# A change to a kernel

A Trainium2 kernel in raw Bass. Each change is traced through the code before it is run; then its result is given, and at the end why.

## The inputs

From the reference program:

~~~python
kernel_name = 'mk_adaln_d2_jaxref_r8_1da97c'
~~~

The reference program's inputs, by name, type and shape:

~~~text
L0_attn_x: float32 [8, 256, 128]
L0_attn_Wq: float32 [128, 128]
L0_attn_bq: float32 [128]
L0_attn_Wk: float32 [128, 128]
L0_attn_bk: float32 [128]
L0_attn_Wv: float32 [128, 128]
L0_attn_bv: float32 [128]
L0_attn_Wo: float32 [128, 128]
L0_attn_bo: float32 [128]
L0_ffn_router_w: float32 [16, 128]
L0_ffn_gate_up_proj: float32 [16, 128, 256]
L0_ffn_down_proj: float32 [16, 128, 128]
L0_ffn_shared_gate_w: float32 [512, 128]
L0_ffn_shared_up_w: float32 [512, 128]
L0_ffn_shared_down_w: float32 [128, 512]
L0_c: float32 [8, 128]
L0_wmod: float32 [128, 768]
L1_attn_W_Q: float32 [128, 128]
L1_attn_W_K: float32 [128, 128]
L1_attn_W_V: float32 [128, 128]
L1_attn_W_O: float32 [128, 128]
L1_ffn_w_gate: float32 [352, 128]
L1_ffn_w_up: float32 [352, 128]
L1_ffn_w_down: float32 [128, 352]
L1_c: float32 [8, 128]
L1_wmod: float32 [128, 768]
~~~

## The kernel

This version passes the check below. Parts that the changes do not touch are left out, as marked.

~~~python
from contextlib import ExitStack
import concourse.bass as bass
from concourse import mybir
ALU = mybir.AluOpType
ACT = mybir.ActivationFunctionType
AX_X = mybir.AxisListType.X
F32 = mybir.dt.float32
BF16 = mybir.dt.bfloat16
I32 = mybir.dt.int32
U32 = mybir.dt.uint32
ds = bass.ds
P = 128
NB, SEQ = 8, 256
TPB = SEQ // P
NT = NB * TPB
TOK = NB * SEQ
H, DH = 16, 8
HH = H // 2
NPART = 3
STACK = NPART * NPART * DH
# ... lines 21 to 23 left out
BLK = 32
NBLK = SEQ // BLK
# ... lines 26 to 28 left out
SCALE = float(DH) ** -0.5
# ... lines 30 to 37 left out
QB = 16
# ... lines 39 to 41 left out
VW = H * (DH + 1)
MAGIC = 1.5 * 2.0 ** 23
SA, CA, GA, SB, CB, GB = range(6)
def build(nc, x_in, ct_in, wmod_in, wattn0_in, bcol_in, brow_in, wattn1_in, router_in, wsh_in, wshd_in,
          wgu_in, wdn_in, ffn_up_in, ffn_down_in, out):
    with ExitStack() as ctx:
# ... lines 48 to 51 left out
        x = sb("x", [P, NT, P])
        hT = sb("hT", [P, TOK])
        h = sb("h", [P, NT, P])
# ... lines 55 to 57 left out
        wattn = [sb(f"wattn{i}", [P, 4, P]) for i in range(2)]
# ... lines 59 to 65 left out
        stats = sb("stats", [P, NT, 6])
        lnt = sb("lnt", [P, 8, NT])
        xn = sb("xn", [P, 2, TPB, P])
        half = sb("half", [P, NT])
# ... lines 70 to 86 left out
        ps = ctx.enter_context(nc.psum_tensor("ps", [P, 8, 512], F32))
# ... lines 88 to 91 left out
        q_dram = nc.dram_tensor("q_parts", (NB, NPART, DH, H, SEQ), BF16).ap()
        k_dram = nc.dram_tensor("k_parts", (NB, NPART, DH, H, SEQ), BF16).ap()
# ... lines 94 to 104 left out
        v_nat = r.take(NT * P).rearrange("p (t e) -> p t e", t=NT)
# ... lines 106 to 109 left out
        oT = r.take(TPB * P)
# ... lines 111 to 114 left out
        den = r.take(16)
        minus1 = r.take(H * SEQ // 2, BF16)
        masks = r.take(1024, BF16)
        r = Region()
        h_scaled = r.take(NT * P).rearrange("p (t e) -> p t e", t=NT)
        gathered = h_scaled
        shared = r.take(NT * P).rearrange("p (t e) -> p t e", t=NT)
        pos_i = r.take(NT, I32)
# ... lines 123 to 130 left out
        sh_silu = [r.take(512) for _ in range(2)]
        et = lambda dt=F32: r.take(E * NT, dt).rearrange("p (e t) -> p e t", e=E)
# ... lines 133 to 140 left out
        top, low, score, pos = (r.take(NT) for _ in range(4))
# ... lines 142 to 155 left out
        vexp = r.take(NB * NBLK * VW).rearrange("p (n c) -> p n c", c=VW)
        wqk_hd = r.take(2 * P).rearrange("p (s c) -> p s c", s=2)
        head_of = r.take(16)
        kmask, vmask4 = r.take(4), r.take(4)
# ... lines 160 to 167 left out
        def sems(prefix, names="", **start):
            named = made.setdefault(prefix, {n: sem(f"{prefix}_{n}") for n in names.split()})
            return {**named, **{n + "0": start.get(n, 0) for n in named}}
        s_in = sems("in", "x ct wmod wmod1 attn bias")
# ... lines 172 to 175 left out
        mod = [sems(f"mod{i}", "col_mm col_read col_done bc_mm bc_read") for i in range(2)]
        LN_HALVES = NT // LN_UNROLL
        ln = [sems("ln", "stat fold root xn xn_free bank_free")]
        for i, xn_end in ((1, NT), (2, 2 * NT + LN_HALVES), (3, 3 * NT + LN_HALVES)):
            ln.append(sems("ln", stat=NT * i, fold=7 * i, root=i, xn=xn_end, xn_free=(NB + 2) * ((i + 1) // 2),
# ... lines 181 to 204 left out
        def pe_mod(pe, L):
# ... lines 206 to 208 left out
            for b in range(NB):
                if b >= 2:
                    pe.wait_ge(m["bc_read"], b - 1)
                for n, kind in enumerate((GA, SB, CB)):
                    mm = pe.matmul(ps_nat[b % 2][:, n * P:(n + 1) * P], modc[:, L, kind, b:b + 1].to_broadcast([P, P]),
                                   ident[:], start=True, stop=True)
                mm.then_inc(m["bc_mm"], 1)
        def pe_mod_gb(pe, L):
            m = mod[L]
            for g in range(2):
                pe.wait_ge(m["bc_read"], NB - 1 + g)
                for b in range(4):
                    mm = pe.matmul(ps_nat[g][:, b * P:(b + 1) * P],
                                   modc[:, L, GB, 4 * g + b:4 * g + b + 1].to_broadcast([P, P]), ident[:],
# ... lines 223 to 230 left out
        def act_mod_gb(act, L):
            m = mod[L]
            if L:
                act.wait_ge(moe["added"], 5)
# ... lines 235 to 241 left out
        def dve_ln_stats(dve, s):
            with dve.Fori(0, NT // LN_UNROLL) as i:
# ... lines 244 to 246 left out
        def dve_ln_fold(dve, s):
            dve.wait_ge(s["stat"], s["stat0"] + NT)
# ... lines 249 to 297 left out
        def pe_project_qk(pe, s, L, k_src, i):
            if i == 0:
                pe.sem_inc(s["qk_free"], 4)
            for turn in range(2):
                c = 2 * i + turn
                pe.wait_ge(s["qk_free"], s["qk_free0"] + 4 * i + 2 * turn + 2)
                for side, src in ((0, hT), (1, k_src)):
                    pe.matmul(ps_t[turn][:, side * 512:side * 512 + 512], wattn[L][:, side, :],
# ... lines 306 to 365 left out
        def pe_project_v(pe, s, L, src):
            for t in range(NT):
                mm = pe.matmul(V_BANKS[t // 4][:, t % 4 * P:(t % 4 + 1) * P], src[:, t * P:(t + 1) * P],
                               wattn[L][:, 2, :], start=True, stop=True)
                if t % 4 == 3:
                    mm.then_inc(s["v_mm"], 1)
        def dve_v_out(dve, s, L):
            for g in range(NT // 4):
                dve.wait_ge(s["v_mm"], s["v_mm0"] + g + 1)
                dst = v_nat[:, 4 * g:4 * g + 4, :]
                src = V_BANKS[g].rearrange("p (t e) -> p t e", t=4)
                if L == 0:
                    dve.tensor_tensor(dst, src, brow[:, 0, :].unsqueeze(1).to_broadcast([P, 4, P]),
# ... lines 379 to 381 left out
        class Att:
            def __init__(self, L):
# ... lines 384 to 389 left out
                self.s = sems("att", "qk_free qk_mm full_free part_free part0 part1 rest1 v_mm v_read "
                                  "nat_mm nat_read max_hi max_lo t_mm exp pv o_read misc_mm misc_read den "
                                  "y_added v_aug v_zero rows_zero consts")
                for n in ("stored", "stack", "rows"):
                    made["att"][n] = [[sem(f"att_{n}{i}{j}") for j in range(2)] for i in range(2)]
                self.s = sems("att", stored=(0, 0))
# ... lines 396 to 422 left out
        att[1].s = sems("att", qk_free=12, qk_mm=8, full_free=12, part_free=12, part0=8, part1=8, rest1=8, v_mm=4,
                         v_read=4, nat_mm=att[0].nat * NB, nat_read=att[0].nat * NB, max_hi=2 * NB, max_lo=2 * NB,
                         t_mm=att[0].slots * NB, exp=att[0].slots * NB, pv=att[0].slots * NB, o_read=2 * NB,
                         misc_mm=6 * NB + 1, misc_read=6 * NB, den=2 * NB, y_added=NB + 1, v_aug=NB, v_zero=4, rows_zero=5,
                         consts=64, stack=64 * NB // 2, rows=16 * NB // 2, stored=(64, 64))
# ... lines 428 to 441 left out
        def pe_scores(pe, a, b, p, k, u):
# ... lines 443 to 446 left out
            if not isinstance(g, int) or g >= 2:
                pe.wait_ge(s["exp"], s["exp0"] + g - 1)
# ... lines 449 to 453 left out
            mm.then_inc(s["t_mm"], 1)
        def pe_values(pe, a, b, p, u):
            s = a.s
            pe.wait_ge(s["exp"], s["exp0"] + a.slots * b + u + 1)
# ... lines 458 to 468 left out
            mm.then_inc(s["pv"], 1)
# ... lines 470 to 493 left out
        def pe_out(pe, a, b):
            s = a.s
            pe.wait_ge(s["misc_read"], s["misc_read0"] + a.misc(b, "wo"))
            for qt in range(TPB):
                mm = pe.matmul(ps_m[:, qt * P:(qt + 1) * P], oT[:, qt * P:(qt + 1) * P], wattn[a.L][:, 3, :],
# ... lines 499 to 526 left out
        def pe_attention(pe, a):
            pe.sem_inc(a.s["misc_mm"], 1)
            pe.wait_ge(a.s["consts"], a.s["consts0"] + 16 * (4 if a.L == 0 else 8))
# ... lines 530 to 572 left out
        def dve_normalise(dve, a, b, hf):
# ... lines 574 to 581 left out
            dn = den.rearrange("p (t g) -> p t g", t=TPB)
            dve.reciprocal(dn, m[:, :, :, DH]).then_inc(s["den"], 1)
            dve.wait_ge(s["den"], s["den0"] + g + 1)
            dve.tensor_tensor(o_nat[:, :, hf * 64:hf * 64 + 64].rearrange("p t (g c) -> p t g c", c=DH),
                              m[:, :, :, 0:DH], dn.unsqueeze(3).to_broadcast([P, TPB, 8, DH]),
                              ALU.mult).then_inc(s["misc_read"], 1)
        def dve_gate(dve, a, b):
# ... lines 589 to 592 left out
            g = bc[:, ds(b, 1), 0, :].to_broadcast([P, TPB, P])
# ... lines 594 to 644 left out
        def act_exp(act, a, b, u):
            s = a.s
            g = a.slots * b + u
            act.wait_ge(s["t_mm"], s["t_mm0"] + g + 1)
            if not isinstance(g, int) or g >= 2:
                act.wait_ge(s["pv"], s["pv0"] + g - 1)
            act.activation(prob[u % 2], ps_t[u % 2], ACT.Exp, scale=SCALE).then_inc(s["exp"], 1)
        def act_o_out(act, a, b, hf):
            s = a.s
            act.wait_ge(s["pv"], s["pv0"] + a.slots * b + (hf + 1) * a.hs)
# ... lines 655 to 657 left out
        def act_oT_out(act, a, b):
# ... lines 659 to 662 left out
            act.activation(oT, ps_m[:, 0:TPB * P], ACT.Copy).then_inc(s["misc_read"], 1)
# ... lines 664 to 681 left out
        def pool_v_aug(pool, a, b, p):
            s = a.s
            if not isinstance(b, int) or b >= 2:
                pool.wait_ge(s["pv"], s["pv0"] + a.slots * (b - 1))
            pool.tensor_copy(v_aug[p][:, :, :, 0:DH],
                             v_nat[:, ds(TPB * b, TPB), :].rearrange("p t (h d) -> p t h d", d=DH))\
# ... lines 688 to 693 left out
        def pool_output_bias(pool):
            pool.wait_ge(mod[0]["bc_read"], NB + 2)
            pool.wait_ge(s_in["bias"], 32)
            pool.wait_ge(ln[0]["xn"], NT)
            pool.tensor_tensor(h[:, 0:NB, :], bc[:, :, 0, :], brow[:, 1, :].unsqueeze(1).to_broadcast([P, NB, P]),
# ... lines 699 to 701 left out
            pool.tensor_tensor(xb, xb, h[:, 0:NB, :].unsqueeze(2).to_broadcast([P, NB, TPB, P]),
                               op=ALU.add).then_inc(s_bo, 1)
            pool.wait_ge(s_bo, 2)
        def pool_attention(pool, a):
            s = a.s
            pool.wait_ge(s["v_read"], s["v_read0"] + NT // 4)
# ... lines 708 to 719 left out
        def zero_stacks(eng, a):
            s = a.s
            if a.L:
                eng.wait_ge(moe["expert"], 1)
                eng.wait_ge(moe["sh_out"], 5)
# ... lines 725 to 727 left out
        def pad_values(eng, a):
            s = a.s
            for p in range(2):
                eng.memset(v_aug[p][:, :, :, DH + 1:32], 0.0).then_inc(s["v_zero"], 1)
                eng.memset(v_aug[p][:, :, :, DH:DH + 1], 1.0).then_inc(s["v_zero"], 1)
        def pool_constants(pool, a):
# ... lines 734 to 738 left out
            if a.L == 1:
                kmask, qmask = mask_rows()
                pool.memset(kmask, 0.0).then_inc(s["rows_zero"], 1)
# ... lines 742 to 744 left out
                pool.affine_select(out=kmask, in_=kmask, compare_op=ALU.not_equal, fill=1.0, base=0,
# ... lines 746 to 748 left out
        def mask_rows():
            v = [masks[0:BPT, i * 512:(i + 1) * 512].rearrange("p (g b n) -> p g b n", g=4, b=BPT)
                 for i in range(2)]
            return v
        def sp_constants(sp, a):
            s = a.s
            sp.wait_ge(s["rows_zero"], s["rows_zero0"] + (5 if a.L == 0 else 9))
            for p in range(2):
                for g in range(2):
                    sp.dma_start(stack_k[p][ROW_MAX:ROW_MAX + 2, g * HH:(g + 1) * HH, :],
                                 minus1[0:2, :].rearrange("p (h t) -> p h t", h=HH)).then_inc(s["consts"], 16)
                if a.L == 1:
                    for n, st in enumerate((stack_k, stack_q)):
                        src = masks[0:BPT, n * 512:(n + 1) * 512].rearrange("p (g t) -> p g t", t=P)
                        dst = st[p][ROW_MASK:ROW_MASK + BPT].rearrange("p h t -> p (h t)")
                        sp.dma_start(dst.rearrange("p (a n) -> p a n", n=512),
                                     src.rearrange("p g t -> p (g t)").unsqueeze(1).to_broadcast([BPT, 8, 512]))\
                            .then_inc(s["consts"], 16)
        def sp_stack(sp, a, b, p, hf):
            s = a.s
            if not isinstance(b, int) or b >= 2:
                sp.wait_ge(s["t_mm"], s["t_mm0"] + a.slots * (b - 2) + (hf + 1) * a.hs)
            heads = slice(HH * hf, HH * hf + HH)
            q_rows = q_dram[ds(b, 1), :, :, heads, :].rearrange("a i d h t -> a (i d) (h t)")
            sp.dma_start(stack_q[p][0:STACK, heads, :], q_rows.to_broadcast([NPART, NPART * DH, HH * SEQ]))\
              .then_inc(s["stack"][hf][p], 16)
            for j in range(NPART):
                k_rows = k_dram[ds(b, 1), j, :, heads, :].rearrange("a d h t -> a d (h t)")
                sp.dma_start(stack_k[p][j * NPART * DH:(j + 1) * NPART * DH, heads, :],
                             k_rows.to_broadcast([NPART, DH, HH * SEQ])).then_inc(s["stack"][hf][p], 16)
# ... lines 779 to 791 left out
        def sp_attention(sp, a):
            s = a.s
            sp_iteration(sp, a, 0, 0)
            if a.L == 0:
                sp.dma_start(w_gu, wgu_in).then_inc(moe["weights"], 16)
# ... lines 797 to 800 left out
            if a.L == 0:
                sp.dma_start(w_dn, wdn_in).then_inc(moe["weights"], 16)
                sp.dma_start(wmod[:, 1], wmod_in[:, 1]).then_inc(s_in["wmod1"], 16)
                sp.wait_ge(moe["zero"], 1)
                for q in range(8):
                    sp.dma_start(slot_dram[q * 512:(q + 1) * 512, :].rearrange("(p a) e -> p (a e)", p=P), zeros[:])\
                        .then_inc(moe["zeroed"], 16)
            sp_iteration(sp, a, NB - 2, 0, tail=True)
            sp_iteration(sp, a, NB - 1, 1, last=True, tail=True)
        moe = sems("moe", "zero zeroed weights consts h_ready hT_bank hT logit_mm router onehot count_mm "
                   "pos expert score scaled scattered up_mm up_read sh_silu sh_act down_mm sh_out "
                   "tA_mm slot_T gu_mm silu act tB_mm ex_T y_mm y added")
        moe["slot_in"] = [sem(f"moe_slot_in{p}") for p in range(4)]
        moe["y_stored"] = [sem(f"moe_y_stored{p}") for p in range(2)]
        moe["gathered"] = [sem(f"moe_gathered{p}") for p in range(2)]
        def dve_ln_half(dve, s, ready, i):
# ... lines 817 to 823 left out
            spread = lambda kind: bc[:, ds(nb * i, nb), kind, :].unsqueeze(2).to_broadcast([P, nb, TPB, P])
# ... lines 825 to 828 left out
        def pe_h_transpose(pe, part_):
            for t in range(LN_UNROLL * part_, LN_UNROLL * (part_ + 1)):
                if t % LN_UNROLL == 0:
                    pe.wait_ge(moe["h_ready"], t // LN_UNROLL + 1)
                if t % 4 == 0 and t >= 8:
                    pe.wait_ge(moe["hT"], t // 4 - 1)
                tr = pe.transpose(ps_nat[t // 4 % 2][:, t % 4 * P:(t % 4 + 1) * P], h[:, t, :], ident[:])
                if t % 4 == 3:
                    tr.then_inc(moe["hT_bank"], 1)
        def act_hT_out(act, part_):
            for g in (2 * part_, 2 * part_ + 1):
                act.wait_ge(moe["hT_bank"], g + 1)
                act.activation(hT[:, g * 512:(g + 1) * 512], ps_nat[g % 2], ACT.Copy).then_inc(moe["hT"], 1)
        def pool_moe_constants(pool):
            m = moe
            pool.memset(ones, 1.0).then_inc(m["consts"], 1)
            pool.memset(tri, 1.0).then_inc(m["consts"], 1)
            pool.memset(not_first, 1.0).then_inc(m["consts"], 1)
            pool.memset(ones_e, 1.0).then_inc(m["consts"], 1)
            pool.iota(tile_no_i, pattern=[[1, CAP], [0, E]], base=0, channel_multiplier=0).then_inc(m["consts"], 1)
            pool.iota(expert[:, 0:E], pattern=[[-1, E]], base=E, channel_multiplier=0).then_inc(m["consts"], 1)
            pool.wait_ge(m["consts"], 6)
            pool.affine_select(out=tri, in_=tri, compare_op=ALU.is_ge, fill=0.0, base=-1,
                               pattern=[[1, P]], channel_multiplier=-1).then_inc(m["consts"], 1)
            pool.memset(not_first[:, :, 0:1], 0.0).then_inc(m["consts"], 1)
            pool.tensor_copy(tile_no, tile_no_i).then_inc(m["consts"], 1)
            pool.tensor_copy(by_low, expert[:, 0:E]).then_inc(m["consts"], 1)
        MOE_CONSTS = 10
        def pe_router(pe):
            pe.wait_ge(moe["hT"], 4)
            for t in range(NT):
                mm = pe.matmul(ps_nat[0][:, t * E:(t + 1) * E], hT[:, t * P:(t + 1) * P], w_router,
                               start=True, stop=True)
            mm.then_inc(moe["logit_mm"], 1)
        def dve_pick(dve):
            m, te = moe, lambda a: a.rearrange("p e t -> p t e")
            dve.wait_ge(m["logit_mm"], 1)
            dve.tensor_copy(te(logit), ps_nat[0][:, 0:NT * E].rearrange("p (t e) -> p t e", t=NT)).then_inc(m["router"], 1)
# ... lines 867 to 869 left out
            dve.tensor_tensor(is_top, logit, top.unsqueeze(1).to_broadcast([P, E, NT]), ALU.is_equal).then_inc(m["router"], 1)
            dve.wait_ge(m["router"], 3)
            dve.wait_ge(m["consts"], MOE_CONSTS)
            weight = by_low.unsqueeze(2).to_broadcast([P, E, NT])
# ... lines 874 to 877 left out
            dve.tensor_tensor(onehot, weight, low.unsqueeze(1).to_broadcast([P, E, NT]), ALU.is_equal).then_inc(m["router"], 1)
            dve.wait_ge(m["router"], 6)
            dve.tensor_copy(onehotb, onehot).then_inc(m["onehot"], 1)
        def act_score(act):
            act.wait_ge(moe["router"], 2)
            act.activation(score, top, ACT.Sigmoid).then_inc(moe["score"], 1)
        def pe_count(pe):
            pe.wait_ge(moe["onehot"], 1)
            flat = onehotb.rearrange("p e t -> p (e t)")
            pe.matmul(ps_nat[1][:, 0:E * NT], tri, flat, start=True, stop=True)
            pe.matmul(ps_nat[1][:, 256:256 + E * NT], ones, flat, start=True, stop=True).then_inc(moe["count_mm"], 1)
        def dve_scale(dve):
            m = moe
            dve.wait_ge(m["score"], 1)
            dve.tensor_tensor(h_scaled, h[:], score.unsqueeze(2).to_broadcast([P, NT, P]), ALU.mult).then_inc(m["scaled"], 1)
        def dve_slots(dve):
            m = moe
# ... lines 895 to 904 left out
            step(dve.tensor_scalar(part_tiles, upto[:, :, NT - 1], 1.0 / P, (P - 1.0) / P - 0.5 + 0.5 / P,
# ... lines 906 to 912 left out
            step(dve.tensor_tensor(slot_of, rank_in, start_slot.unsqueeze(2).to_broadcast([P, E, NT]), ALU.add))
# ... lines 914 to 916 left out
            step(dve.tensor_tensor(past, end.unsqueeze(1).to_broadcast([P, CAP, E]), tile_no, ALU.is_le))
# ... lines 918 to 920 left out
        def pool_scatter(pool):
            m = moe
# ... lines 923 to 925 left out
            for t in range(NT):
                pool.indirect_dma_start(slot_dram, bass.IndirectOffsetOnAxis(ap=pos_i[:, t:t + 1], axis=0),
                                        h_scaled[:, t, :], None).then_inc(m["scattered"], 16)
        def pool_gather(pool):
            m = moe
            for p in range(2):
                pool.wait_ge(m["y_stored"][p], 16 * NGROUP // 2)
            for t in range(NT):
                pool.indirect_dma_start(gathered[:, t, :], None, y_dram,
                                        bass.IndirectOffsetOnAxis(ap=pos_i[:, t:t + 1], axis=0)).then_inc(m["gathered"][2 * t // NT], 16)
        def dve_moe_add(dve):
            m = moe
            by_batch = lambda a: a.rearrange("p (b t) e -> p b t e", t=TPB)
            gb = bc[:, :, 3, :].unsqueeze(2).to_broadcast([P, NB, TPB, P])
            dve.wait_ge(m["sh_out"], 5)
            dve.tensor_tensor(by_batch(shared), by_batch(shared), gb, ALU.mult).then_inc(m["added"], 1)
            dve.wait_ge(m["added"], 1)
            dve.tensor_tensor(x[:], x[:], shared, ALU.add).then_inc(m["added"], 1)
            for i in range(2):
                dve.wait_ge(m["gathered"][i], 16 * NT // 2)
                half_ = slice(i * NT // 2, (i + 1) * NT // 2)
                g = by_batch(gathered[:, half_, :])
                dve.tensor_tensor(g, g, gb[:, i * NB // 2:(i + 1) * NB // 2], ALU.mult).then_inc(m["added"], 1)
                dve.wait_ge(m["added"], 2 * i + 3)
                dve.tensor_tensor(x[:, half_, :], x[:, half_, :], gathered[:, half_, :], ALU.add).then_inc(m["added"], 1)
            dve.wait_ge(m["added"], 6)
        def pe_shared(pe):
            m = moe
            pe.sem_inc(m["up_read"], 2)
            pe.sem_inc(m["down_mm"], 1)
            def down(c, f):
                pe.wait_ge(m["sh_act"], 4 * c + f + 1)
# ... lines 958 to 962 left out
                mm.then_inc(m["down_mm"], 1)
            def chunk(c):
                for f in range(FT):
# ... lines 966 to 969 left out
                    mm.then_inc(m["up_mm"], 1)
# ... lines 971 to 983 left out
        def act_shared(act):
            m = moe
            def chunk(c):
                for f in range(FT):
                    act.wait_ge(m["up_mm"], 4 * c + f + 1)
                    act.activation(sh_silu[f % 2], ps_t[f % 2][:, 0:512], ACT.Silu).then_inc(m["sh_silu"], 1)
# ... lines 990 to 995 left out
        def dve_shared(dve):
            m = moe
            def chunk(c):
                for f in range(FT):
                    dve.wait_ge(m["sh_silu"], 4 * c + f + 1)
                    dve.wait_ge(m["down_mm"], 4 * c + 1)
                    dve.tensor_tensor(shT[f], sh_silu[f % 2], ps_t[f % 2][:, 512:1024], ALU.mult).then_inc(m["sh_act"], 1)
                    dve.wait_ge(m["sh_act"], 4 * c + f + 1)
                    dve.sem_inc(m["up_read"], 1)
                dve.wait_ge(m["down_mm"], 4 * c + 5)
# ... lines 1006 to 1043 left out
        def sp_experts(sp):
            m = moe
# ... lines 1046 to 1056 left out
            sp.wait_ge(m["scattered"], 16 * NT)
            staged(sp, [(0, load), (6, store)], NGROUP, 4, 2)
        def pe_experts(pe):
            m = moe
# ... lines 1061 to 1089 left out
                mm.then_inc(m["tB_mm"], 1)
            def down(t):
                p = t.buf(2)
                w = weights_of(w_dn, t)
                pe.wait_ge(m["ex_T"], t.i + 1)
                if t.reuses(2):
                    pe.wait_ge(m["y"], t.i - 1)
                for k in range(GT):
                    mm = pe.matmul(Y_BANK[p][:, k, :], ex_T[p][:, k, :], w[k], start=True, stop=True)
                mm.then_inc(m["y_mm"], 1)
            pe.wait_ge(m["expert"], 1)
            pe.wait_ge(m["sh_out"], 5)
            pe.wait_ge(m["up_read"], 18)
            staged(pe, [(0, t_in), (1, gate_up), (2, t_act), (3, down)], NGROUP, 4, 2)
        def act_experts(act):
            m = moe
            def silu(t):
                act.wait_ge(m["gu_mm"], t.i + 1)
                act.activation(ex_silu[t.buf(2)], G_BANK[t.buf(2)][:, :, 0:F], ACT.Silu).then_inc(m["silu"], 1)
            def act_T(t):
                act.wait_ge(m["tB_mm"], t.i + 1)
                if t.reuses(2):
                    act.wait_ge(m["y_mm"], t.i - 1)
                act.activation(ex_T[t.buf(2)], B_BANK[t.buf(2)], ACT.Copy).then_inc(m["ex_T"], 1)
            staged(act, [(1, silu), (2, act_T)], NGROUP, 2, 3)
        def dve_experts(dve):
            m = moe
            def slot(t):
                dve.wait_ge(m["tA_mm"], t.i + 1)
                if t.reuses(2):
                    dve.wait_ge(m["gu_mm"], t.i - 1)
                dve.tensor_copy(slot_T[t.buf(2)], A_BANK[t.buf(2)]).then_inc(m["slot_T"], 1)
            def gated(t):
                p = t.buf(2)
                dve.wait_ge(m["silu"], t.i + 1)
                if t.reuses(2):
                    dve.wait_ge(m["tB_mm"], t.i - 1)
                dve.tensor_tensor(ex_act[p], ex_silu[p], G_BANK[p][:, :, F:2 * F], ALU.mult).then_inc(m["act"], 1)
            def result(t):
                dve.wait_ge(m["y_mm"], t.i + 1)
                dve.tensor_copy(ex_y[:, ds(t.i, 1), :, :].rearrange("p g t e -> p (g t) e"), Y_BANK[t.buf(2)])\
                   .then_inc(m["y"], 1)
            staged(dve, [(0, slot), (4, result), (1, gated)], NGROUP, 2, 3)
        sel = sems("sel", "sum mm read score picked copied")
        sums = stats[:].rearrange("p t s -> p (t s)")[:, 0:NB * NBLK]
        pooled = sb("pooled", [P, 2, NB, NBLK])
        block_score = sb("block_score", [NBLK, NBLK])
        best8 = sb("best8", [NBLK, 8])
        best_at = sb("best_at", [NBLK, 8], U32)
        h_sel = h[:].rearrange("p t e -> p (t e)")
        def dve_block_sums(dve):
            dve.wait_ge(ln[2]["bank_free"], ln[2]["bank_free0"] + NB + 2)
            dve.tensor_reduce(sums, hT[:].rearrange("p (n k) -> p n k", k=BLK), AX_X, ALU.add).then_inc(sel["sum"], 1)
        def pe_block_qk(pe):
            pe.wait_ge(sel["sum"], 1)
            pe.wait_ge(mod[1]["col_read"], 1)
            for side in range(2):
                mm = pe.matmul(ps_m[:, side * 64:side * 64 + 64], wattn[1][:, side, :], sums, start=True, stop=True)
            mm.then_inc(sel["mm"], 1)
            pe.wait_ge(sel["read"], 1)
            for b in range(NB):
                mm = pe.matmul(ps_m[0:NBLK, 256:256 + NBLK], pooled[:, 0, b, :], pooled[:, 1, b, :],
                               start=b == 0, stop=b == NB - 1)
            mm.then_inc(sel["mm"], 1)
        def dve_select(dve):
            dve.wait_ge(sel["mm"], 1)
            dve.tensor_copy(pooled[:].rearrange("p a b n -> p (a b n)"), ps_m[:, 0:128]).then_inc(sel["read"], 1)
            dve.wait_ge(sel["mm"], 2)
            dve.tensor_copy(block_score[:], ps_m[0:NBLK, 256:256 + NBLK]).then_inc(sel["score"], 1)
            dve.wait_ge(sel["score"], 1)
            dve.max(best8[:], block_score[:]).then_inc(sel["score"], 1)
            dve.wait_ge(sel["score"], 2)
            dve.max_index(best_at[:], best8[:], block_score[:]).then_inc(sel["picked"], 1)
            dve.wait_ge(sel["picked"], 1)
            dve.tensor_scalar(best_at[:], best_at[:], NBLK - 1, None, ALU.min).then_inc(sel["picked"], 1)
            dve.wait_ge(sel["picked"], 2)
            blocks = lambda a: a.rearrange("p (b i n) -> p b i n", b=NB, i=NBLK)
            for i in range(NBLK):
                best = nc.values_load(best_at[i:i + 1, 0:1], engines=[mybir.EngineType.DVE], min_val=0, max_val=NBLK - 1,
                                      skip_runtime_bounds_check_because="the line above bounds it")
# ... lines 1170 to 1177 stand in the diff
        B_KV, B_MISC = ps[:, 6, :], ps[:, 7, :]
        def pool_blocks_constants(pool):
            m = blk
            spread = head_of.rearrange("p (h r) -> p h r", r=4)
            pool.memset(head_of, 1.0).then_inc(m["consts"], 1)
            pool.memset(vmask4, 1.0).then_inc(m["consts"], 1)
            pool.wait_ge(m["consts"], 2)
            pool.affine_select(out=spread, in_=spread, compare_op=ALU.is_ge, fill=0.0, base=0,
                               pattern=[[-DH, 4], [-32, 4]], channel_multiplier=1).then_inc(m["consts"], 1)
            pool.affine_select(out=vmask4, in_=vmask4, compare_op=ALU.is_ge, fill=0.0, base=0,
                               pattern=[[-32, 4]], channel_multiplier=1).then_inc(m["consts"], 1)
            pool.wait_ge(m["consts"], 4)
            pool.affine_select(out=spread, in_=spread, compare_op=ALU.is_ge, fill=0.0, base=DH - 1,
                               pattern=[[DH, 4], [32, 4]], channel_multiplier=-1).then_inc(m["consts"], 1)
            pool.affine_select(out=vmask4, in_=vmask4, compare_op=ALU.is_ge, fill=0.0, base=31,
# ... lines 1193 to 1204 stand in the diff
                pe.matmul(ps[:, c, :], wqk_hd[:, 0, :], hT[:, c * 512:(c + 1) * 512], start=True, stop=True)\
                  .then_inc(m["q_mm"], 1)
            def keys(c):
                if c:
                    pe.wait_ge(m["v_exp"], 4 * c)
                pe.matmul(B_KV, wqk_hd[:, 1, :], h_sel[:, c * 512:(c + 1) * 512], start=True, stop=True)\
                  .then_inc(m["k_mm"], 1)
            def values(t):
                if t % 4 == 0:
                    pe.wait_ge(m["k_exp"], 4 * (t // 4) + 4)
                else:
                    pe.wait_ge(m["v_exp"], t)
                for i in range(BPT):
                    at = t * P + i * BLK
                    for a in range(4):
                        mm = pe.matmul(B_KV[32 * a:32 * a + 32, i * P:(i + 1) * P], h_sel[:, at:at + BLK],
                                       wattn[1][:, 2, :], start=True, stop=True)
                mm.then_inc(m["v_mm"], 1)
            def scores(b):
# ... lines 1224 to 1230 stand in the diff
                        for r_ in range(4):
                            rows = slice(32 * r_, 32 * r_ + 32)
                            mm = pe.matmul(B_SC[r_][32 * i:32 * i + 32, t * P:(t + 1) * P],
# ... lines 1234 to 1240 stand in the diff
                    mm = pe.transpose(B_T[:, u * P:(u + 1) * P], b_prob[b % 2][:, u * P:(u + 1) * P], ident[:])
                mm.then_inc(m["t_mm"], 1)
            def weighted(b):
                pe.wait_ge(m["pT"], b + 1)
                pe.wait_ge(m["v_exp"], 2 * b + 2)
                if b:
                    pe.wait_ge(m["gated"], b)
                for t in range(TPB):
                    for r_ in range(4):
                        for i in range(BPT):
                            n = (b * TPB + t) * BPT + i
                            at = (r_ * TPB + t) * P + 32 * i
                            mm = pe.matmul(B_MISC[32 * i:32 * i + 32, t * VW + 36 * r_:t * VW + 36 * r_ + 36],
                                           b_pT[b % 2][:, at:at + 32], vexp[:, n, 36 * r_:36 * r_ + 36],
# ... lines 1255 to 1261 stand in the diff
            def project(b):
                pe.wait_ge(m["oT"], b + 1)
                for t in range(TPB):
# ... lines 1265 to 1274 stand in the diff
            values(1)
            for s in range(NB + 3):
                if 0 <= s - 1 < NB:
                    prob_T(s - 1)
                if 0 <= s - 3 < NB:
                    out_T(s - 3)
                if s < NB:
                    scores(s)
                if 0 <= s - 3 < NB:
                    project(s - 3)
                if s + 1 < NB:
                    if s % 2 == 0 and s // 2 + 1 < 4:
                        for t in (2 * s + 2, 2 * s + 3):
                            values(t)
                        keys(s // 2 + 1)
                    else:
                        for t in (2 * s + 2, 2 * s + 3):
                            values(t)
                if 0 <= s - 2 < NB:
                    weighted(s - 2)
        def act_blocks(act):
            m = blk
            def queries(c):
                act.wait_ge(m["q_mm"], c + 1)
                act.activation(qT[:, c * 512:(c + 1) * 512], ps[:, c, :], ACT.Copy).then_inc(m["q_sb"], 1)
            def keys(c):
                act.wait_ge(m["k_mm"], c + 1)
                for a in range(4):
# ... lines 1303 to 1309 stand in the diff
                if b >= 2:
                    act.wait_ge(m["pv"], b - 1)
                act.activation(b_pT[b % 2], B_T, ACT.Copy).then_inc(m["pT"], 1)
# ... lines 1313 to 1319 stand in the diff
            act.wait_ge(m["kmask"], 1)
            keys(0)
            for s in range(NB + 3):
                if 0 <= s - 1 < NB:
                    prob_T(s - 1)
                if 0 <= s - 3 < NB:
                    out_T(s - 3)
                if s % 2 == 0 and s // 2 + 1 < 4:
                    keys(s // 2 + 1)
                if s < NB:
                    exp(s)
        def dve_blocks(dve):
            m = blk
            def values(t):
                dve.wait_ge(m["v_mm"], t + 1)
                dst = vexp[:, t * BPT:(t + 1) * BPT, :].rearrange("p n (h c) -> p n h c", c=DH + 1)[:, :, :, 0:DH]
                dve.tensor_tensor(dst, B_KV.rearrange("p (n h d) -> p n h d", n=BPT, d=DH),
                                  vmask.rearrange("p (h d) -> p h d", d=DH).unsqueeze(1).to_broadcast([P, BPT, H, DH]),
# ... lines 1338 to 1344 stand in the diff
                if b >= 2:
                    dve.wait_ge(m["t_mm"], b - 1)
                dve.tensor_tensor(b_prob[p].rearrange("p (r g k) -> p r g k", r=4, k=BLK), B_ALL,
                                  mx_.unsqueeze(3).to_broadcast([P, 4, TPB * 4, BLK]), ALU.subtract).then_inc(m["sub"], 1)
            def normalise(b):
                p = b % 2
# ... lines 1351 to 1364 stand in the diff
                                  B_MISC[:, 0:TPB * P].rearrange("p (t e) -> p t e", t=TPB),
                                  bc[:, b:b + 1, 0, :].to_broadcast([P, TPB, P]), ALU.mult).then_inc(m["gated"], 1)
            def next_stats(b):
                dve.wait_ge(m["added"], b + 1)
                for k in range(TPB):
# ... lines 1370 to 1376 stand in the diff
                if s < NB:
                    softmax(s)
                if s + 1 < NB:
                    values(2 * s + 2)
                    values(2 * s + 3)
                if 0 <= s - 3 < NB:
                    gate(s - 3)
                if 0 <= s - 2 < NB:
                    normalise(s - 2)
                if 0 <= s - 4 < NB:
                    next_stats(s - 4)
        def pool_blocks(pool):
            m = blk
            for b in range(NB):
                pool.wait_ge(m["gated"], b + 1)
                xs = x[:, b * TPB:(b + 1) * TPB, :]
                pool.tensor_tensor(xs, xs, b_y[b % 2].rearrange("p (t e) -> p t e", t=TPB), op=ALU.add)\
                    .then_inc(m["added"], 1)
        ffn = sems("ffn", "loaded q_step w_rounded h_rounded a_rounded wq wT_mm wT h_ready aq_step hq tA_mm xT gu_mm silu act aq tB_mm aT down y added")
        s_out = sem("out_stored")
        wuT = wmod[:, 0, :, :].rearrange("p k e -> p (k e)")[:, 0:2 * W1]
        wdT = wattn[0][:, 0:3, :]
        r = Region()
        PW, PP = 2 * W1, 2 * P
        h_norm, h_magic, hq, xT = ([r.take(PP) for _ in range(2)] for _ in range(4))
        h_max, h_scale, h_inv = ([r.take(PP // QB) for _ in range(2)] for _ in range(3))
        f_silu, f_act, f_q, f_norm, f_magic = ([r.take(PW) for _ in range(2)] for _ in range(5))
        f_max, f_scale, f_inv = ([r.take(PW // QB) for _ in range(2)] for _ in range(3))
        aT = [r.take(6 * P).rearrange("p (t f n) -> p t f n", t=2, f=3) for _ in range(2)]
        f_y = [r.take(PP) for _ in range(2)]
        Q_STEPS = 7
        def fp4(eng, *operands):
            blk = lambda a: a.rearrange("p (n k) -> p n k", k=QB)
            C = 1.5 * 2.0 ** 22
            wide = lambda a: a.unsqueeze(2).to_broadcast([P, a.shape[-1], QB])
            for k in range(Q_STEPS):
                for src, norm, magic, mx_, scale, inv, step, n0 in operands:
                    if k:
                        eng.wait_ge(step, n0 + k)
                    if k == 0:
                        ins = eng.tensor_reduce(mx_, blk(src), AX_X, ALU.max, apply_absolute_value=True)
                    elif k == 1:
                        ins = eng.tensor_scalar(scale, mx_, 1.0 / 6.0, 1e-12, ALU.mult, ALU.max)
                    elif k == 2:
                        ins = eng.reciprocal(inv, scale)
                    elif k == 3:
                        ins = eng.scalar_tensor_tensor(blk(norm), blk(src), 1.0 - 2.0 ** -21, wide(inv), ALU.mult, ALU.mult)
                    elif k == 4:
                        ins = eng.tensor_scalar(magic.bitcast(I32), norm.bitcast(I32), 0x7F800000, None, ALU.bitwise_and)
                    elif k == 5:
                        ins = eng.tensor_scalar(magic, magic, 1.0, C, ALU.max, ALU.mult)
                    else:
                        ins = eng.tensor_tensor(norm, norm, magic, ALU.add)
                    ins.then_inc(step, 1)
        def scaled(eng, out_, norm, magic, scale, rounded, n):
            blk = lambda a: a.rearrange("p (n k) -> p n k", k=QB)
            eng.tensor_tensor(norm, norm, magic, op=ALU.subtract).then_inc(rounded, 1)
            eng.wait_ge(rounded, n)
            n = norm.shape[-1] // QB
            return eng.tensor_tensor(blk(out_), blk(norm), scale.unsqueeze(2).to_broadcast([P, n, QB]), op=ALU.mult)
        def sp_ffn_weights(sp):
            sp.wait_ge(att[0].s["misc_read"], att[0].misc(NB - 1, "wo") + 1)
            sp.dma_start(wu_nat[:, 0:5, :], ffn_up_in[0:5 * P, :].rearrange("(t p) k -> p t k", p=P)).then_inc(ffn["loaded"], 16)
            sp.dma_start(wu_nat[:, 5, :], ffn_up_in[2 * W1 - P:2 * W1, :]).then_inc(ffn["loaded"], 16)
            sp.dma_start(wd_nat, ffn_down_in).then_inc(ffn["loaded"], 16)
        def dve_ffn_weights(dve):
            f = ffn
            dve.wait_ge(f["loaded"], 48)
            wu = wu_nat.rearrange("p t k -> p (t k)")
            fp4(dve, (wu, q_norm, q_magic, q_max, q_scale, q_inv, f["q_step"], 0))
            dve.wait_ge(f["q_step"], Q_STEPS)
            scaled(dve, wu, q_norm, q_magic, q_scale, f["w_rounded"], 1).then_inc(f["wq"], 1)
            dve.wait_ge(f["wq"], 1)
            qn, qm, qx, qs, qi = q_norm[:, 0:W1], q_magic[:, 0:W1], q_max[:, 0:W1B], q_scale[:, 0:W1B], q_inv[:, 0:W1B]
            fp4(dve, (wd_nat, qn, qm, qx, qs, qi, f["q_step"], Q_STEPS))
            dve.wait_ge(f["q_step"], 2 * Q_STEPS)
            scaled(dve, wd_nat, qn, qm, qs, f["w_rounded"], 2).then_inc(f["wq"], 1)
        def pe_ffn_weights(pe):
            f = ffn
            pe.wait_ge(f["wq"], 2)
# ... lines 1457 to 1472 left out
        NPAIR = NT // 2
# ... lines 1474 to 1537 left out
        def dve_ffn(dve):
# ... lines 1539 to 1560 left out
            def gated(t):
                dve.wait_ge(f["down"], t.i + 1)
                if t.reuses(2):
                    dve.wait_ge(f["added"], t.i - 1)
                dve.tensor_tensor(pairs(f_y[t.buf(2)]), pairs(FY), bc[:, ds(t.i, 1), 3, :].to_broadcast([P, 2, P]),
# ... lines 1566 to 1575 left out
            staged(dve, [(0, quantise_next, 2), (4, gated)], NPAIR, 2, 3)
        def pool_ffn(pool):
# ... lines 1578 to 1590 left out
            def add(t):
                pool.wait_ge(f["y"], t.i + 1)
                xt = x[:, ds(2 * t.i, 2), :]
                pool.tensor_tensor(xt, xt, pairs(f_y[t.buf(2)]), op=ALU.add).then_inc(f["added"], 1)
            staged(pool, [(0, h_out), (2, a_out), (4, add)], NPAIR, 2, 3)
        def sp_out(sp):
            with sp.Fori(0, NPAIR) as t:
                sp.wait_ge(ffn["added"], t + 1)
# ... lines 1599 to 1602 left out
        def _(sp):
# ... lines 1604 to 1606 left out
            sp.dma_start(wattn[0][:], wattn0_in).then_inc(s_in["attn"], 16)
            sp.dma_start(bcol[:], bcol_in).then_inc(s_in["bias"], 16)
            sp.dma_start(brow[:], brow_in.unsqueeze(0).to_broadcast([P, 2, P])).then_inc(s_in["bias"], 16)
            for dst, src in ((w_router, router_in), (w_sh, wsh_in), (w_shd, wshd_in)):
                sp.dma_start(dst, src).then_inc(moe["weights"], 16)
# ... lines 1612 to 1615 left out
            sp.dma_start(wattn[1][:], wattn1_in).then_inc(s_in["attn"], 16)
# ... lines 1617 to 1619 left out
        def _(pool):
            pool.memset(half[:], -0.5).then_inc(s_half, 1)
            pool.memset(zeros[:], 0.0).then_inc(moe["zero"], 1)
# ... lines 1623 to 1660 left out
        def _(dve):
# ... lines 1662 to 1672 left out
            with dve.Fori(0, LN_HALVES) as i:
                dve_ln_half(dve, ln[1], moe["h_ready"], i)
# ... lines 1675 to 1687 left out
        def _(pe):
# ... lines 1689 to 1697 left out
            pe.wait_ge(att[0].s["v_read"], NT // 4)
# ... lines 1699 to 1701 left out
            pe.wait_ge(moe["y"], NGROUP)
# ... lines 1703 to 1711 left out
def lay_out(inputs):
    import numpy as np
    a = {k: np.asarray(v) for k, v in inputs.items()}
    dh = np.arange(P).reshape(H, DH).T.reshape(-1)
# ... lines 1716 to 1745 left out
~~~

## The check

Each version is built for the chip and then run in the instruction-level simulator with its race detector on. The run must end, and the outputs must be finite and agree with the reference within bounds. A version can fail by a data race, a semaphore race, a deadlock, NaN or inf, wrong values, a read of memory that it has not written, or a refusal by the build. The simulator fills memory that was never written with NaN and refuses most reads of bytes that still belong to an earlier tile.

## Change 1, to the kernel above

~~~diff
--- before.py
+++ after.py
@@ -1170,8 +1170,11 @@
                 dve.tensor_copy(blocks(h_sel)[:, :, i, :],
                                 blocks(hT[:])[:, :, ds(best, 1), :].rearrange("p b i n -> p b (i n)"))\
                    .then_inc(sel["copied"], 1)
-        blk = sems("blk", "consts masks kmask w q_mm q_sb k_mm k_exp v_mm v_exp s_mm max sub exp t_mm pT pv den o oT_mm "
-                   "oT wo_mm gated added")
+        blk = sems("blk", "consts kmask q_mm q_sb k_mm k_exp v_mm v_exp max t_mm pT pv o oT_mm "
+                   "oT gated added")
+        for name, shared_with, n in (("s_mm", "up_mm", NT), ("sub", "sh_act", NT), ("exp", "sh_silu", NT),
+                                     ("wo_mm", "down_mm", NT + 1)):
+            blk.update({name: moe[shared_with], name + "0": n})
         B_SC = [ps[:, i, 0:TPB * P] for i in range(4)]
         B_ALL = ps[:, 0:4, 0:TPB * P].rearrange("p r (t h k) -> p r (t h) k", t=TPB, h=4)
         B_T = ps[:, 4:6, :].rearrange("p a n -> p (a n)")
@@ -1193,12 +1196,12 @@
                                pattern=[[32, 4]], channel_multiplier=-1).then_inc(m["consts"], 1)
             pool.wait_ge(m["consts"], 6)
             pool.tensor_copy(vmask.rearrange("p (r h d) -> p r h d", r=4, h=4),
-                             vmask4.unsqueeze(1).unsqueeze(3).to_broadcast([P, 4, 4, DH])).then_inc(m["masks"], 1)
+                             vmask4.unsqueeze(1).unsqueeze(3).to_broadcast([P, 4, 4, DH])).then_inc(m["consts"], 1)
             ones_col = vexp.rearrange("p n (r h c) -> p (n r) h c", r=4, h=4)[:, :, :, DH]
-            pool.tensor_copy(ones_col, vmask4.unsqueeze(1).to_broadcast([P, NB * NBLK * 4, 4])).then_inc(m["masks"], 1)
+            pool.tensor_copy(ones_col, vmask4.unsqueeze(1).to_broadcast([P, NB * NBLK * 4, 4])).then_inc(m["consts"], 1)
             pool.wait_ge(s_in["attn"], 32)
             pool.tensor_copy(wqk_hd.rearrange("p s (h d) -> p s h d", d=DH),
-                             wattn[1][:, 0:2, :].rearrange("p s (d h) -> p s h d", d=DH)).then_inc(m["w"], 1)
+                             wattn[1][:, 0:2, :].rearrange("p s (d h) -> p s h d", d=DH)).then_inc(m["consts"], 1)
         def pe_blocks(pe):
             m = blk
             def queries(c):
@@ -1224,7 +1227,7 @@
                 pe.wait_ge(m["q_sb"], b // 2 + 1 if b else 4)
                 pe.wait_ge(m["k_exp"], 4 * (b // 2) + 4)
                 if b:
-                    pe.wait_ge(m["sub"], b)
+                    pe.wait_ge(m["sub"], m["sub0"] + b)
                 for t in range(TPB):
                     for i in range(BPT):
                         at = b * SEQ + t * P + i * BLK
@@ -1234,7 +1237,7 @@
                                            qT[rows, at:at + BLK], kexp[rows, :, at:at + BLK], start=True, stop=True)
                 mm.then_inc(m["s_mm"], 1)
             def prob_T(b):
-                pe.wait_ge(m["exp"], b + 1)
+                pe.wait_ge(m["exp"], m["exp0"] + b + 1)
                 if b:
                     pe.wait_ge(m["pT"], b)
                 for u in range(8):
@@ -1255,7 +1258,7 @@
                                            start=True, stop=True)
                 mm.then_inc(m["pv"], 1)
             def out_T(b):
-                pe.wait_ge(m["o"], b + 1)
+                pe.wait_ge(m["o"], 2 * b + 2)
                 for t in range(TPB):
                     mm = pe.transpose(B_MISC[:, t * P:(t + 1) * P], b_o[b % 2][:, t * P:(t + 1) * P], ident[:])
                 mm.then_inc(m["oT_mm"], 1)
@@ -1265,10 +1268,10 @@
                     mm = pe.matmul(B_MISC[:, t * P:(t + 1) * P], b_oT[b % 2][:, t * P:(t + 1) * P], wattn[1][:, 3, :],
                                    start=True, stop=True)
                 mm.then_inc(m["wo_mm"], 1)
-            pe.wait_ge(m["w"], 1)
+            pe.wait_ge(m["consts"], 9)
             for c in range(4):
                 queries(c)
-            pe.wait_ge(m["masks"], 2)
+            pe.wait_ge(m["consts"], 8)
             pe.wait_ge(sel["copied"], NBLK)
             keys(0)
             values(0)
@@ -1303,7 +1306,7 @@
                     act.activation(kexp[:, a, c * 512:(c + 1) * 512], B_KV, ACT.Copy, scale=kmask[:, a:a + 1])\
                        .then_inc(m["k_exp"], 1)
             def exp(b):
-                act.wait_ge(m["sub"], b + 1)
+                act.wait_ge(m["sub"], m["sub0"] + b + 1)
                 act.activation(b_prob[b % 2], b_prob[b % 2], ACT.Exp, scale=SCALE).then_inc(m["exp"], 1)
             def prob_T(b):
                 act.wait_ge(m["t_mm"], b + 1)
@@ -1313,7 +1316,7 @@
             def out_T(b):
                 act.wait_ge(m["oT_mm"], b + 1)
                 if b >= 2:
-                    act.wait_ge(m["wo_mm"], b - 1)
+                    act.wait_ge(m["wo_mm"], m["wo_mm0"] + b - 1)
                 act.activation(b_oT[b % 2], B_MISC[:, 0:TPB * P], ACT.Copy).then_inc(m["oT"], 1)
             for c in range(4):
                 queries(c)
@@ -1338,7 +1341,7 @@
                                   ALU.mult).then_inc(m["v_exp"], 1)
             def softmax(b):
                 p = b % 2
-                dve.wait_ge(m["s_mm"], b + 1)
+                dve.wait_ge(m["s_mm"], m["s_mm0"] + b + 1)
                 mx_ = b_max[p].rearrange("p (r g) -> p r g", r=4)
                 dve.tensor_reduce(mx_, B_ALL, AX_X, ALU.max).then_inc(m["max"], 1)
                 dve.wait_ge(m["max"], b + 1)
@@ -1351,14 +1354,14 @@
                 dve.wait_ge(m["pv"], b + 1)
                 o = B_MISC[:, 0:TPB * VW].rearrange("p (t h c) -> p t h c", t=TPB, c=DH + 1)
                 dn = b_den[p].rearrange("p (t h) -> p t h", t=TPB)
-                dve.reciprocal(dn, o[:, :, :, DH]).then_inc(m["den"], 1)
-                dve.wait_ge(m["den"], b + 1)
+                dve.reciprocal(dn, o[:, :, :, DH]).then_inc(m["o"], 1)
+                dve.wait_ge(m["o"], 2 * b + 1)
                 if b >= 2:
                     dve.wait_ge(m["oT_mm"], b - 1)
                 dve.tensor_tensor(b_o[p].rearrange("p (t h d) -> p t h d", t=TPB, d=DH), o[:, :, :, 0:DH],
                                   dn.unsqueeze(3).to_broadcast([P, TPB, H, DH]), ALU.mult).then_inc(m["o"], 1)
             def gate(b):
-                dve.wait_ge(m["wo_mm"], b + 1)
+                dve.wait_ge(m["wo_mm"], m["wo_mm0"] + b + 1)
                 if b >= 2:
                     dve.wait_ge(m["added"], b - 1)
                 dve.tensor_tensor(b_y[b % 2].rearrange("p (t e) -> p t e", t=TPB),
@@ -1370,7 +1373,7 @@
                     dve_ln_tile_stats(dve, ln[3], TPB * b + k)
             dve.wait_ge(m["consts"], 6)
             dve.tensor_reduce(kmask, head_of.rearrange("p (h r) -> p h r", r=4), AX_X, ALU.max).then_inc(m["kmask"], 1)
-            dve.wait_ge(m["masks"], 2)
+            dve.wait_ge(m["consts"], 8)
             values(0)
             values(1)
             for s in range(NB + 4):
~~~

### Trace

1. The diff, in order.
   - `blk` loses its own `masks`, `w`, `s_mm`, `sub`, `exp`, `den`, `wo_mm`. Four of these become aliases of `moe` semaphores: `s_mm`/`up_mm`, `sub`/`sh_act` and `exp`/`sh_silu` with base NT, `wo_mm`/`down_mm` with base NT + 1.
   - `pool_blocks_constants`: the copies into `vmask`, `ones_col` and `wqk_hd` now increment `consts`.
   - `pe_blocks`: `scores` and `prob_T` waits gain bases, `out_T` waits `o` at 2b+2, and the start waits become `consts` 9 and 8.
   - `act_blocks`: `exp` and `out_T` waits gain bases.
   - `dve_blocks`: `softmax` and `gate` gain bases, `normalise` uses `o` twice, and the mask wait is `consts` 8.
   - No buffer, PSUM bank, shape or operand changes.

2. Final value of `up_mm`. NT = 8 * 2 = 16. ACT waits `m["up_mm"], 4 * c + f + 1`, so each chunk makes four increments. Chunks of 512 tokens over TOK = 2048 give c = 0..3. `pe.wait_ge(m["up_read"], 18)` against `sem_inc(m["up_read"], 2)` and one `sem_inc` per f confirms 16 passes. The last shared wait is 4*3+3+1 = 16, so base 16 is right.

3. Final values of `sh_act` and `sh_silu`. `dve.tensor_tensor(shT[f], ...).then_inc(m["sh_act"], 1)` runs once per f, and the wait after it is 4c+f+1, again ending at 16. ACT's Silu increments `sh_silu` once per f, and DVE waits 4c+f+1, ending at 16. An extra hidden increment per chunk would break these per-chunk formulas, so both bases are closed by the printed counts.

4. Final value of `down_mm`. `pe.sem_inc(m["down_mm"], 1)` sets 1, and `down(c, f)` adds one each time. DVE waits `4 * c + 5` after a chunk: 5, 9, 13, 17. The end is 17 = NT + 1, which matches.

5. Can a second engine now increment one of the four? `s_mm` and `wo_mm` are incremented by PE matmuls in `scores` and `project`, as `up_mm` and `down_mm` were by PE. `sub` comes from DVE's subtract, as `sh_act` from DVE. `exp` comes from ACT, as `sh_silu` from ACT. Each has one producing engine before and after. The Trainium skill's TensorE page states that matmuls complete in program order and that ACT and DVE queues are strict FIFO, so value 16 + k (17 + k for `wo_mm`) names exactly the k-th block increment.

6. Could a shared-expert wait be met by a block increment, or the reverse? A block wait starts at 17 for `s_mm`, `sub`, `exp` and 18 for `wo_mm`, above the old totals. An old wait never asks above 16 or 17, and those counts exist before PE, DVE or ACT reaches block work on its own queue. `pe_experts` also waits `sh_out` 5 and `up_read` 18 before layer 1. Neither direction crosses.

7. Values by hand, b = 0: `scores(0)` waits `q_sb` 4 and `k_exp` 4, then raises `s_mm` to 17. `softmax(0)` waits 16+0+1 = 17 and raises `sub` to 17. ACT `exp(0)` waits 17 and raises `exp` to 17. `prob_T(0)` waits 17. Middle, b = 3: `scores(3)` waits `sub` 19, which is three subtractions, b = 0..2; that still guards the overwrite of banks 0..3. Last, b = 7: `s_mm` 24, `sub` 24, `exp` 24, all reached by NB = 8 increments.

8. `wo_mm` trips: `project(0)` makes 18, and `gate(0)` waits 17+0+1 = 18. ACT `out_T(2)` waits 17+1 = 18, so project(0) has read `b_oT[0]`. `out_T(7)` waits 23, which project(5) makes. `gate(7)` waits 25, the last value. No wait is beyond reach.

9. The `o` semaphore. For b = 0 the reciprocal makes 1, DVE waits 1, and the multiply makes 2; `out_T(0)` waits 2. For b = 3: 7, wait 7, 8, and PE waits 8. For b = 7: 15, 16, and PE waits 16. Could PE pass after only the reciprocal? 2b+1 is below 2b+2, so no; `b_o` is complete and B_MISC has been read before the transposes overwrite it. The DVE wait on 2b+1 also covers the read of `dn` after its write, which the Trainium skill's Vector engine page says needs a semaphore.

10. `consts` in `pool_blocks_constants`: two memsets make 2, two selects 4, two more 6, then `pool.wait_ge(m["consts"], 6)`, `vmask` 7, `ones_col` 8, `wqk_hd` 9. The own waits of 2, 4 and 6 still precede any further increment. DVE's `consts` 6 for `head_of` is met only by the first six, because the seventh is issued after Pool's own wait for 6.

11. Can DVE's `consts` 8 be met by `vmask` and `wqk_hd` without `ones_col`? The three have no Pool wait on each other. The GPSIMD page says an instruction completes only when all eight cores are done, and the TensorE page gives per-Q7 strict FIFO. A core reaches the ninth only after its share of the eighth, so 8 means both masks. The DVE `values` writes touch columns 0:DH while `ones_col` is column DH, so those bytes are disjoint as well.

12. PE now waits 9 before `queries`, then 8, which is already true. Formerly it waited `w` 1, the third of the same three Pool copies. Is there a cycle? Pool's `wqk_hd` copy waits only `s_in["attn"]` 32, supplied by the two `wattn` loads, so none appears here.

13. Names: `masks`, `w` and `den` no longer exist in `blk`; every printed use is replaced in the diff. `moe` is built before the loop that reads it, and `sems` returns a fresh dict, so `update` leaves the originals alone. The engine bodies at lines 1623-1660 and 1675-1711 are partly left out; whether one waits on an aliased name is not visible.

14. Forecast: no printed line yields a miscount, an early wait or a cycle. The riskiest new access is PE's transpose in `out_T` after the merged `o`, closed by `pe.wait_ge(m["o"], 2 * b + 2)`; next is the four aliases, closed by totals 16, 16, 16 and 17. The version should pass.

Verdict before the run: it passes the check (chance of passing: 88 in 100).

### Result

The version passed the check. It also gave the right result on a Trainium2 chip.

## Why change 1 passed

A near version failed with a data race:

~~~text
PsumBankConflict: PSUM bank conflict (core 0): DVE READ(ps) and the earlier PE WRITE(ps) both use PSUM bank 7, partitions 0-31, and nothing orders them: the earlier instruction is PE instruction #2061 and engine DVE is only synchronized with PE instructions through #2059.
Prior Instruction I-6794 :  PE Matmult out=[dt.float32@ps_set+3712:[[4096, 128], [1, 128]]] in=[dt.float32@wattn1_set+384:[[512, 128], [1, 128]], dt.float32@arena_set+4736:[[25600, 128], [1, 128]]] start_tensor_calc=True stop_tensor_calc=True tile_size=(128, 128) tile_position=(0, 0)  update:S[moe_down_mm]++1
[cut]
~~~

From that version to this one:

~~~diff
--- before.py
+++ after.py
@@ -1173,6 +1173,7 @@
         blk = sems("blk", "consts kmask q_mm q_sb k_mm k_exp v_mm v_exp max t_mm pT pv o oT_mm "
                    "oT gated added")
-        for name, shared_with in (("s_mm", "up_mm"), ("sub", "sh_act"), ("exp", "sh_silu"), ("wo_mm", "down_mm")):
-            blk.update({name: moe[shared_with], name + "0": NT})
+        for name, shared_with, n in (("s_mm", "up_mm", NT), ("sub", "sh_act", NT), ("exp", "sh_silu", NT),
+                                     ("wo_mm", "down_mm", NT + 1)):
+            blk.update({name: moe[shared_with], name + "0": n})
         B_SC = [ps[:, i, 0:TPB * P] for i in range(4)]
         B_ALL = ps[:, 0:4, 0:TPB * P].rearrange("p r (t h k) -> p r (t h) k", t=TPB, h=4)
~~~

The fragile place is the reuse of `down_mm` as `wo_mm`. The shared-expert phase leaves it at 17: `pe.sem_inc(m["down_mm"], 1)` adds 1, and sixteen `down` calls add one each, as DVE's last `4 * c + 5` wait at c = 3 confirms. The entry `("wo_mm", "down_mm", NT + 1)` starts from that total, so `gate(0)` waits for 18, which only `project(0)` makes.

The near version gave all four aliases the base `NT`. Then `gate(b)` waited for 17 + b: 17 already stood for b = 0, and each later value was reached one projection early. The message fits. Its PE matmul writes `ps` at 3712 = 7 * 512 + 128, the t = 1 half of bank 7, reads `wattn1` from 384 (slice 3) and updates `moe_down_mm`, so it is the second matmul of a `project`. The DVE read, which the message does not name by line, is likely `gate` reading `B_MISC`; b is not named.

The other three bases are 16, their true totals. The deciding rule comes from the code: a wait on a reused counter starts from its exact final value. The diff shows the base one too small, and the message shows the bank 7 accesses left unordered. Before the change, `wo_mm` was its own semaphore counting from zero. The near version on a chip: not run.

The trace in hindsight. Step 4 decided it: the extra `sem_inc` gives 1 + 16 = 17, and step 8 carries that to 18 for `gate(0)` and 25 for `gate(7)`. Steps 2 and 3 recount to 16 for the other aliases, step 9 to 2b+1 and 2b+2 for `o`, and steps 10 and 11 to 8 and 9 for `consts`. Step 13 leaves open whether left-out engine bodies wait on an aliased name; the passing run answers that only for the program as checked. Step 11 rests on per-Q7 FIFO order from the Trainium skill, with the right result on the chip consistent with it.

To carry over. When a later phase reuses a semaphore from an earlier one, add up every increment of the earlier phase, initial `sem_inc` credits included, for each semaphore separately, and compare that total with the new base.
